# A change to a kernel

A Trainium2 kernel in raw Bass. Each change is traced through the code before it is run; then its result is given, and at the end why.

## The inputs

From the reference program:

~~~python
kernel_name = 'mk_macaron_d1_jaxref_r2_e80290'
_drawn_inputs = setup_inputs
def setup_inputs(seed: int=0):
    np.random.seed(seed)
    _w = jnp.asarray
    def _L0_attn_setup():
        import jax, jax.numpy as jnp
        import numpy as np
        N_HEAD = 16
        EPS = 1e-06
        def _linear_attention(q, k, v):
            B, H, D = (q.shape[1], q.shape[2], q.shape[3])
            def step(carry, qkv_t):
                S, z = carry
                qt, kt, vt = qkv_t
                S = S + kt[..., :, None] * vt[..., None, :]
                z = z + kt
                num = jnp.einsum('bhi,bhij->bhj', qt, S)
                den = jnp.sum(qt * z, axis=-1, keepdims=True)
                return ((S, z), num / (den + EPS))
            S0 = jnp.zeros((B, H, D, D), q.dtype)
            z0 = jnp.zeros((B, H, D), q.dtype)
            _, y = jax.lax.scan(step, (S0, z0), (q, k, v))
            return y
        key = jax.random.key(seed)
        k1, k2, k3 = jax.random.split(key, 3)
        B, T, C = (2, 1024, 512)
        x = jax.random.normal(k1, (B, T, C), dtype=jnp.float32)
        w_attn = jax.random.normal(k2, (C, 3 * C), dtype=jnp.float32) * 0.02
        w_proj = jax.random.normal(k3, (C, C), dtype=jnp.float32) * 0.02
        return {'x': x, 'w_attn': w_attn, 'w_proj': w_proj}
    _L0_attn_in = _L0_attn_setup()
    def _L0_ffn_setup():
        import jax, jax.numpy as jnp
        import numpy as np
        D_MODEL = 512
        M = 64
        INNER = 16
        key = jax.random.key(seed)
        ks = jax.random.split(key, 9)
        def init(k, shape, fan_in):
            bound = 1.0 / np.sqrt(fan_in)
            return jax.random.uniform(k, shape, jnp.float32, -bound, bound)
        x = jax.random.normal(ks[0], (16, 2048, D_MODEL), dtype=jnp.float32)
        Win = init(ks[1], (D_MODEL, M), D_MODEL)
        bin_ = init(ks[2], (M,), D_MODEL)
        W1 = init(ks[3], (M, INNER), 1)
        b1 = init(ks[4], (M, INNER), 1)
        W2 = init(ks[5], (M, INNER), INNER)
        b2 = init(ks[6], (M,), INNER)
        Wout = init(ks[7], (M, D_MODEL), M)
        bout = init(ks[8], (D_MODEL,), M)
        return {'x': x, 'Win': Win, 'bin_': bin_, 'W1': W1, 'b1': b1, 'W2': W2, 'b2': b2, 'Wout': Wout, 'bout': bout}
    _L0_ffn_in = _L0_ffn_setup()
    _d = {'L0_attn_x': _L0_attn_in['x'], 'L0_attn_w_attn': _L0_attn_in['w_attn'], 'L0_attn_w_proj': _L0_attn_in['w_proj'], 'L0_ffn_Win': _L0_ffn_in['Win'], 'L0_ffn_bin_': _L0_ffn_in['bin_'], 'L0_ffn_W1': _L0_ffn_in['W1'], 'L0_ffn_b1': _L0_ffn_in['b1'], 'L0_ffn_W2': _L0_ffn_in['W2'], 'L0_ffn_b2': _L0_ffn_in['b2'], 'L0_ffn_Wout': _L0_ffn_in['Wout'], 'L0_ffn_bout': _L0_ffn_in['bout']}
    _x0 = _d['L0_attn_x']
    _d['L0_attn_x'] = jax.random.normal(jax.random.fold_in(jax.random.key(seed), 1), (16, 1024, 512), dtype=_x0.dtype)
    del _x0
    return _d
def setup_inputs(seed=0):
    import zlib
    import numpy as np
    out = dict(_drawn_inputs(seed))
    spreads = {}
    factors = {'L0_ffn_bin_': 8.0}
    for name, (base, spread) in spreads.items():
        noise = np.random.default_rng([zlib.crc32(name.encode()), seed]).standard_normal(out[name].shape)
        drawn = base * np.exp(spread * noise) if base else spread * noise
        out[name] = jnp.asarray(drawn.astype(out[name].dtype))
    for name, factor in factors.items():
        out[name] = (out[name] * factor).astype(out[name].dtype)
    return out
~~~

## The kernel

This version passes the check below. Parts that the changes do not touch are left out, as marked.

~~~python
from contextlib import ExitStack
import concourse.bass as bass
from concourse import mybir
F32 = mybir.dt.float32
F32R = mybir.dt.float32r
ALU = mybir.AluOpType
ACT = mybir.ActivationFunctionType
P = 128
TILES = 4
BLK = P * TILES
SLOTS = 5
D = 32
KC = 4
M = 64
INNER = 16
HB = BLK // 2
# ... lines 17 to 22 stand in the diff
    def wait_ge(self, sem, value):
        if value > self.passed.get(id(sem), 0):
            self.passed[id(sem)] = value
            self.eng.wait_ge(sem, value)
def f32(ap):
    return ap.bitcast(F32)
def macaron_kernel(nc, x, w_attn, w_proj, Win, bin_, W1, b1, W2, b2, Wout, bout, out):
    B, T, C = x.shape
    NB = B * T // BLK
    PER = T // BLK
    assert C == 512 and W1.shape == (M, INNER) and T == 2 * BLK
    xv = x.rearrange("b t c -> (b t) c").rearrange("(k q p) c -> k p q c", q=TILES, p=P)
    ov = out.rearrange("b t c -> (b t) c").rearrange("(k q p) c -> k p q c", q=TILES, p=P)
    ctx = ExitStack()
    with ctx:
        def sb(name, shape, dt=F32):
            return ctx.enter_context(nc.sbuf_tensor(name, shape, dt))
        def sem(name):
# ... lines 41 to 48 stand in the diff
        w1c, b1c, w2c = sb("w1c", [P, INNER]), sb("b1c", [P, INNER]), sb("w2c", [P, INNER])
        binc, b2c = sb("binc", [P, 1]), sb("b2c", [P, 1])
        mhalf = sb("mhalf", [P, TILES])
        res = [sb(f"res{i}", [P, TILES, C]) for i in range(SLOTS)]
        xhat = [sb(f"xhat{i}", [P, C]) for i in range(4)]
        xh, xl = sb("xh", [P, KC, BLK], F32R), sb("xl", [P, KC, BLK], F32R)
        qT, kT = sb("qT", [P, 4, BLK]), sb("kT", [P, 4, BLK])
        v = sb("v", [P, TILES, C])
        A = sb("A", [P, 4, 4, P])
        ktok = [sb(f"ktok{i}", [P, C]) for i in range(2)]
# ... lines 59 to 68 stand in the diff
        mv = sb("mv", [P, 3, TILES, 2])
        rstd = sb("rstd", [P, 3, TILES])
        nmr = sb("nmr", [P, 3, TILES])
        zh, zl = sb("zh", [P, BLK], F32R), sb("zl", [P, BLK], F32R)
        bones_r = sb("bones_r", [P, P], F32R)
        bank = [ctx.enter_context(nc.psum_tensor(f"bank{i}", [P, 512], F32)) for i in range(8)]
        NUM = 4
        s_ld = [sem(f"s_ld{i}") for i in range(SLOTS)]
# ... lines 77 to 90 stand in the diff
            sem(f"s_{n}") for n in ("scan", "zc", "zq", "zh", "zl", "den", "rd", "rec", "qn"))
        s_pv, s_v, s_kt, s_ktok = (sem(f"s_{n}") for n in ("pv", "v", "kt", "ktok"))
        s_sc, s_am = ([sem(f"s_{n}{i}") for i in range(4)] for n in ("sc", "am"))
        s_ac = [sem(f"s_ac{i}") for i in range(2)]
        s_qS, s_num, s_yh, s_yl, s_up, s_S, s_po, s_x2 = (
            sem(f"s_{n}") for n in ("qS", "num", "yh", "yl", "up", "S", "po", "x2"))
        def mid(j):
            return 0 <= j < NB
        def last(j):
            return 0 <= j - 1 < NB
        def pre(j):
            return 0 <= j and j + 2 < NB
        def nxt(j):
            return 0 <= j and j + 1 < NB
        def nth_read(b, t):
            return 7 * (b // PER) + TILES * (b % PER) + t
        def nth_update(b, t):
            return 7 * (b // PER) + TILES * (b % PER) + t + 1
        def updates(b, t):
            return not (b % PER == PER - 1 and t == TILES - 1)
        def reads_none(b, t):
# ... lines 112 to 119 stand in the diff
                return s_hbout, 1
# ... lines 121 to 127 stand in the diff
                return s_S, nth_update(b, i)
            return {"den": s_rd, "v": s_v, "key": s_ktok, "xT": s_xTl, "y": s_x2}[kind], 4 * b + i + 1
        spot, came = {}, {}
        def give(ring, products):
            for n, (kind, b, i) in enumerate(products):
                k = ring[n % len(ring)]
                spot[kind, b, i] = k, came.get(k)
                came[k] = emptied(kind, b, i)
# ... lines 136 to 138 left out
        for j in range(NB + 2):
            def there(*products):
                return [(kind, b, i) for kind, b, i in products
                        if 0 <= b < NB and not (kind in ("c1", "o1") and b < 2) and not (kind == "xT" and b == 0)
                        and not (kind == "up" and not updates(b, i))]
            a, n, f = j - 1, j + 1, j + 2
            give(EARLY, there(("q", j, 0), ("q", j, 1), ("k", j, 0), ("k", j, 1), ("c0", a, 0), ("c0", a, 1), ("k", j, 2),
                              ("q", j, 3), ("c0", a, 2), ("den", j, 0), ("c0", a, 3), ("q", j, 2), ("den", j, 1),
# ... lines 147 to 162 stand in the diff
        ALL_SMALL = 16 * 10
        block = ctx.enter_context(nc.Block())
        @block.sync
        def _(eng):
            e = Waits(eng)
            def load(b):
                s = b % SLOTS
                if b >= SLOTS:
# ... lines 171 to 179 stand in the diff
                    eng.dma_start(dst[M * h:M * h + M, :], src).then_inc(s_small, 16)
            for h in range(2):
                eng.dma_start(binc[M * h:M * h + M, :], bin_.rearrange("(m a) -> m a", a=1)).then_inc(s_small, 16)
                eng.dma_start(b2c[M * h:M * h + M, :], b2.rearrange("(m a) -> m a", a=1)).then_inc(s_small, 16)
            eng.dma_start(z2[0:1, 1, :], bout.rearrange("(a n) -> a n", a=1)).then_inc(s_bout, 16)
            wa_v = w_attn.rearrange("(k p) n -> p k n", p=P)
            for n in (1, 0, 2):
                eng.dma_start(wa_st[n][:, :, :], wa_v[:, :, n * C:n * C + C]).then_inc(s_wa[n], 16)
# ... lines 188 to 191 left out
            for b in range(NB):
                e.wait_ge(s_fadd[0], 4 * b + TILES)
                s = b % SLOTS
                eng.dma_start(ov[b], res[s][:, :, :]).then_inc(s_st[s], 16)
                if b + SLOTS < NB:
                    load(b + SLOTS)
            for b in range(NB - SLOTS, NB):
                e.wait_ge(s_st[b % SLOTS], 16 * (b // SLOTS + 1))
        @block.gpsimd
        def _(eng):
            e = Waits(eng)
            eng.memset(ident[:, :], 0.0).then_inc(s_const, 1)
            eng.memset(tri[:, :], 1.0).then_inc(s_const, 1)
            eng.memset(bones[:, :], 0.0).then_inc(s_const, 1)
            eng.memset(S[:, :, :], 0.0).then_inc(s_const, 1)
            eng.memset(ones[:, :], 1.0).then_inc(s_const, 1)
            eng.memset(mhalf[:, :], -0.5).then_inc(s_const, 1)
            e.wait_ge(s_const, 1)
            eng.affine_select(out=ident[:, :], in_=ident[:, :], compare_op=ALU.not_equal, fill=1.0,
                              base=0, pattern=[[-1, P]], channel_multiplier=1).then_inc(s_const, 1)
            e.wait_ge(s_const, 2)
            eng.affine_select(out=tri[:, :], in_=tri[:, :], compare_op=ALU.is_ge, fill=0.0,
                              base=0, pattern=[[1, P]], channel_multiplier=-1).then_inc(s_const, 1)
            for h in range(4):
                e.wait_ge(s_const, 8 + h)
                eng.memset(bones[D * h:D * h + D, D * h:D * h + D], 1.0).then_inc(s_const, 1)
            def rstds(n, b):
                e.wait_ge(s_ag[n], 4 * b + TILES)
                e.wait_ge(s_xn[n], 4 * b)
                eng.tensor_scalar(nmr[:, n, :], mv[:, n, :, 1], LN_EPS, None, ALU.add).then_inc(s_ve[n], 1)
                e.wait_ge(s_ve[n], b + 1)
# ... lines 223 to 236 stand in the diff
                eng.tensor_tensor(r[:, t, :], r[:, t, :], hbout[:, :], ALU.add).then_inc(s_bias[half], 1)
            def zsum(b, g):
                z = z2[:, g % 2, :]
                e.wait_ge(s_scan, 4 * b + g + 1)
                e.wait_ge(s_elu[0], 4 * b + QPOS[g])
                eng.tensor_copy(zc[:, g:g + 1], z[:, BLK - 1:BLK]).then_inc(s_zc, 1)
                e.wait_ge(s_zc, 4 * b + g + 1)
                eng.tensor_tensor(z, qT[:, g, :], z, ALU.mult).then_inc(s_zq, 1)
            def zsplit(b, g):
                e.wait_ge(s_zh, 4 * b + g + 1)
                e.wait_ge(s_den, 4 * b + g)
                eng.tensor_tensor(zl[:, :], z2[:, g % 2, :], f32(zh[:, :]), ALU.subtract).then_inc(s_zl, 1)
            def qnorm(b, g, half):
                w = slice(half * HB, half * HB + HB)
                e.wait_ge(s_rec, 8 * b + 2 * g + half + 1)
                eng.tensor_tensor(qT[:, g, w], qT[:, g, w], z2[:, g % 2, w], ALU.mult).then_inc(s_qn, 1)
            def mask(b, t, h):
                e.wait_ge(s_const, 8)
# ... lines 255 to 260 stand in the diff
                for t in range(TILES):
                    bias(1, b, t)
            weights_lo(1)
            weights_lo(0)
            rstds(L2, 0)
            weights_lo(2)
            rstds(L2, 1)
# ... lines 268 to 318 left out
        def _(eng):
            e = Waits(eng)
            def copy(dst, src, done):
                eng.activation(dst, src, ACT.Copy).then_inc(done, 1)
            def normalise(n, b, t):
                e.wait_ge(s_nmr[n], b + 1)
                if n == L1 and b == 1:
                    e.wait_ge(s_ch[1], 4)
                if n == L2:
                    if b + 1 < NB:
                        e.wait_ge(s_ch[1], 4 * (b + 1) + 4)
                    e.wait_ge(s_ch[0], 4 * (b - 1))
                if n == L3:
                    e.wait_ge(s_xT, min(4 * (b + 1) + t + 1, 4 * NB))
                    e.wait_ge(s_ch[0], 4 * b)
                if n == L1 and b >= 2:
                    e.wait_ge(s_xT, 4 * (b - 2) + t + 1)
                    e.wait_ge(s_ch[0], 4 * (b - 2))
                eng.activation(xhat[t][:, :], res[b % SLOTS][:, t, :], ACT.Identity,
                               bias=nmr[:, n, t:t + 1], scale=rstd[:, n, t:t + 1]).then_inc(s_xn[n], 1)
            def chunk(half, b, c):
                o = c % 2
# ... lines 341 to 380 stand in the diff
                src = bank[spot["xT", b, t][0]][:, :].rearrange("p (c t) -> p c t", c=KC)
                copy(xh[:, :, t * P:t * P + P], src, s_xTh)
            def project(b, which, g):
                dst = (qT, kT)[which]
                k = spot["qk"[which], b, g][0]
                n = 4 * b + (g + 1 if which else QPOS[g])
                e.wait_ge(s_p[which], n)
                e.wait_ge(s_walo, WALO[which])
                e.wait_ge(s_kt, 4 * b)
                eng.activation(dst[:, g, :], bank[k][:, :], ACT.Relu, scale=-1.0).then_inc(s_relu[which], 1)
# ... lines 391 to 396 left out
            def den(b, g):
                e.wait_ge(s_den, 4 * b + g + 1)
                e.wait_ge(s_zl, 4 * b + g + 1)
                eng.activation(z2[:, g % 2, :], bank[spot["den", b, g][0]][:, :], ACT.Identity, bias=EPS).then_inc(s_rd, 1)
            def values(b, t):
                e.wait_ge(s_pv, 4 * b + t + 1)
                e.wait_ge(s_walo, WALO[2])
# ... lines 404 to 409 left out
            def key(b, t):
# ... lines 411 to 414 left out
                copy(ktok[t % 2][:, :], bank[spot["key", b, t][0]][:, :], s_ktok)
            def score(b, t, h):
                e.wait_ge(s_num, 4 * b + t)
                e.wait_ge(s_walo, 4)
                e.wait_ge(s_sc[h], 4 * b + t + 1)
                copy(A[:, h, :, :], bank[h][:, :].rearrange("p (g i) -> p g i", g=4), s_ac[h // 2])
# ... lines 421 to 439 stand in the diff
                for t in range(TILES):
# ... lines 441 to 465 stand in the diff
                normalise(L2, 0, t)
            for t in range(TILES):
                channels(0, t)
            e.wait_ge(s_wa[2], 16)
            copy(wa_h[:, :, 2 * C:], wa_st[2][:, :, :], s_whi)
            e.wait_ge(s_wp, 16)
            copy(wp_h[:, :, :], wp_st, s_whi)
            for j in range(NB + 2):
                lo, hi = (0 if last(j) else 1), (2 if pre(j) else 1)
                ff = last(j) or pre(j)
# ... lines 476 to 505 left out
                if last(j):
                    chunk(0, j - 1, 3)
                if pre(j):
                    normalise(L1, j + 2, 0)
                if mid(j):
                    project(j, 0, 2)
                    den(j, 1)
# ... lines 513 to 519 stand in the diff
                if mid(j):
                    project(j, 1, 3)
                    zsplit(j, 2)
                if pre(j):
                    chunk(1, j + 2, 0)
                    chunk(1, j + 2, 1)
                if mid(j):
                    values(j, 0)
                    den(j, 2)
                    key(j, 0)
                    zsplit(j, 3)
                    values(j, 1)
                if pre(j):
                    chunk(1, j + 2, 2)
                    chunk(1, j + 2, 3)
                if mid(j):
# ... lines 536 to 542 stand in the diff
                hid_all(0, 1, 2)
                if mid(j):
                    values(j, 2)
                    score(j, 0, 2)
                if nxt(j):
                    normalise(L2, j + 1, 2)
# ... lines 549 to 577 left out
                    score(j, 2, 2)
                hid_all(12, 13, 14, 15)
                if mid(j):
# ... lines 581 to 588 stand in the diff
                    ysplit(j, 3)
                    key(j, 3)
# ... lines 591 to 654 stand in the diff
                w = slice(t * P, t * P + P)
                lo_part(xl[:, :, w], bank[spot["xT", b, t][0]][:, :].rearrange("p (c t) -> p c t", c=KC),
                        xh[:, :, w], s_xTl)
            def project(b, which, g):
# ... lines 659 to 661 left out
                eng.scalar_tensor_tensor(dst[:, g, :], bank[spot["qk"[which], b, g][0]][:, :], 0.0, dst[:, g, :],
                                         ALU.max, ALU.add).then_inc(s_elu[which], 1)
            def zsum(b, g):
# ... lines 665 to 671 stand in the diff
                eng.tensor_tensor_scan(z2[:, g % 2, :], kT[:, g, :], kT[:, g, :], 0.0 if first else zc[:, g:g + 1],
                                       ALU.add, ALU.bypass).then_inc(s_scan, 1)
            def rec(b, g, half):
                w = slice(half * HB, half * HB + HB)
                e.wait_ge(s_rd, 4 * b + g + 1)
                eng.reciprocal(z2[:, g % 2, w], z2[:, g % 2, w]).then_inc(s_rec, 1)
            def mask(b, t, h):
                e.wait_ge(s_const, 8)
                e.wait_ge(s_num, 4 * b + t)
                e.wait_ge(s_walo, 4)
# ... lines 682 to 688 left out
            def update(b, t):
                src = bank[spot["up", b, t][0]][:, 0:P].rearrange("p (g n) -> p g n", g=4)
                e.wait_ge(s_up, nth_update(b, t))
                e.wait_ge(s_const, 4)
                e.wait_ge(s_qS, nth_read(b, t))
                e.wait_ge(s_S, nth_update(b, t) - 1)
                for h in range(4):
# ... lines 696 to 698 left out
                    else:
                        op = eng.tensor_tensor(S[d, :, d], src[d, :, :], S[d, :, d], ALU.add)
                    if h == 3:
                        op.then_inc(s_S, 1)
            def outer(b, t):
                r = res[b % SLOTS]
# ... lines 705 to 726 stand in the diff
                    stats_of_sum(L2, b, t)
                if b == 0:
                    for t in range(TILES):
                        channels(0, t)
            for j in range(NB + 2):
                lo, hi = (0 if last(j) else 1), (2 if pre(j) else 1)
                ff = last(j) or pre(j)
# ... lines 734 to 737 left out
                if pre(j):
                    stats(L1, j + 2, 0)
                    stats(L1, j + 2, 1)
# ... lines 741 to 744 left out
                if pre(j):
                    stats(L1, j + 2, 2)
# ... lines 747 to 795 stand in the diff
                    mask(j, 0, 1)
                hid_all(3)
# ... lines 798 to 806 left out
                    mask(j, 1, 1)
                hid_all(7)
# ... lines 809 to 816 stand in the diff
                if mid(j):
                    update(j, 1)
# ... lines 819 to 830 left out
                if mid(j):
                    update(j, 2)
# ... lines 833 to 840 stand in the diff
                    outer(j, 2)
                    ysplit(j, 3)
                if last(j):
                    ff_out(0, j - 1, 0)
                    ff_out(0, j - 1, 1)
                if pre(j):
                    ff_out(1, j + 2, 0)
# ... lines 848 to 861 left out
        def _(eng):
            e = Waits(eng)
            def take(kind, b, i):
                k, ready = spot[kind, b, i]
                if ready:
                    e.wait_ge(*ready)
                return bank[k]
# ... lines 869 to 876 left out
            def chunk(half, b, c):
                n = L1 if half else L3
                o = take(f"c{half}", b, c)
                e.wait_ge(s_const, 7)
                for t in range(TILES):
                    e.wait_ge(s_xn[n], 4 * b + t + 1)
                    op = eng.transpose(o[:, t * P:t * P + P], xhat[t][:, c * P:c * P + P], ident[:, :])
                op.then_inc(s_ch[half], 1)
            def ff_in(half, b, c):
                o = c % 2
                if c == 0:
# ... lines 888 to 913 stand in the diff
                e.wait_ge(s_const, 7)
                for c in range(KC):
                    op = eng.transpose(o[:, c * P:c * P + P], xhat[t][:, c * P:c * P + P], ident[:, :])
                op.then_inc(s_xT, 1)
            def project(b, which, g):
                o = take("qk"[which], b, g)
                col = which * C + g * P
                e.wait_ge(s_walo, WALO[which])
                e.wait_ge(s_xTl, 4 * b + TILES)
                split3(o[:, :], [(wa_h[:, c, col:col + P], wa_l[:, c, col:col + P], xh[:, c, :], xl[:, c, :])
                                 for c in range(KC)]).then_inc(s_p[which], 1)
            def den(b, g):
                o = take("den", b, g)
                e.wait_ge(s_zl, 4 * b + g + 1)
                e.wait_ge(s_bones, 1)
                eng.matmul(o[:, :], bones_r[:, :], zh[:, :], start=True, stop=False)
                eng.matmul(o[:, :], bones_r[:, :], zl[:, :], start=False, stop=True).then_inc(s_den, 1)
            def values(b, t, part):
                o = take("v", b, t) if part == 0 else bank[spot["v", b, t][0]]
                w = slice(t * P, t * P + P)
                e.wait_ge(s_walo, WALO[2])
# ... lines 935 to 938 left out
            def key(b, t):
                o = take("key", b, t)
                e.wait_ge(s_elu[1], 4 * b + 4)
                e.wait_ge(s_const, 7)
# ... lines 943 to 963 left out
            def attend(b, t):
                w = slice(t * P, t * P + P)
                num = bank[NUM]
                first = reads_none(b, t)
# ... lines 968 to 975 stand in the diff
                    e.wait_ge(s_S, nth_update(pb, pt))
                    for g in range(4):
# ... lines 978 to 998 left out
            def outer(b, t, part):
# ... lines 1000 to 1002 left out
                e.wait_ge(s_walo, 4)
                op = split3(o[:, :], [(yh[i][:, g, :], yl[i][:, g, :], wp_h[:, g, :], wp_l[:, g, :])
                                      for g in (2 * part, 2 * part + 1)], part == 0, part == 1)
                if part:
                    op.then_inc(s_po, 1)
            e.wait_ge(s_bout, 16)
            e.wait_ge(s_const, 5)
            o = take("bout", 0, 0)
            eng.matmul(o[:, :], ones[0:1, :], z2[0:1, 1, :], start=True, stop=True).then_inc(s_mbout, 1)
            for b in range(2):
                for c in range(KC):
                    chunk(1, b, c)
                    if c:
# ... lines 1016 to 1023 stand in the diff
            for j in range(NB + 2):
                is_mid, is_last, is_pre, is_nxt = mid(j), last(j), pre(j), nxt(j)
# ... lines 1026 to 1062 left out
                if is_pre:
                    ff_in(1, j + 2, 0)
                    ff_in(1, j + 2, 1)
                    chunk(1, j + 2, 2)
                    chunk(1, j + 2, 3)
                if is_mid:
                    scores(j, 0, 2)
                    key(j, 1)
                    den(j, 3)
# ... lines 1072 to 1082 stand in the diff
                    scores(j, 0, 3)
                    scores(j, 0, 1)
                    values(j, 3, 1)
# ... lines 1086 to 1092 left out
                if is_mid:
                    attend(j, 0)
                    update(j, 0)
# ... lines 1096 to 1103 stand in the diff
                    scores(j, 2, 0)
                    scores(j, 2, 1)
                    attend(j, 1)
# ... lines 1107 to 1121 left out
                if is_mid:
                    outer(j, 2, 0)
                    outer(j, 2, 1)
                    attend(j, 3)
# ... lines 1126 to 1144 stand in the diff
def kernel(**inputs):
    import numpy as _np
    import concourse.bacc as _bacc
# ... lines 1148 to 1161 left out
~~~

## The check

Each version is built for the chip and then run in the instruction-level simulator with its race detector on. The run must end, and the outputs must be finite and agree with the reference within bounds. A version can fail by a data race, a semaphore race, a deadlock, NaN or inf, wrong values, a read of memory that it has not written, or a refusal by the build. The simulator fills memory that was never written with NaN and refuses most reads of bytes that still belong to an earlier tile. The race detector takes semaphore waits and drains, with what follows from them, as order. Queue order serves between TensorE's matmuls and transposes, except in the row-tile case below; on another engine it does not order a compute instruction's write after an earlier compute instruction's read, whatever the distance. It also counts as data races, when nothing orders them, two engines on one PSUM bank and 32-partition quadrant, reads included; two matmuls from different row tiles of one tiling mode into one bank and quadrant; and two Pool instructions in which different Q7 cores both read or both write the same 16 partitions, the cores being counted from each operand's start partition. A wait on an engine's compute instruction covers its earlier compute instructions. Most reads of SBUF or PSUM bytes last written under another tensor's name are refused, padding included.

## Change 1, to the kernel above

~~~diff
--- before.py
+++ after.py
@@ -17,6 +17,7 @@
 LN_EPS, EPS = 1e-5, 1e-6
 L1, L3, L2 = 0, 1, 2
 QPOS = {0: 1, 1: 2, 3: 3, 2: 4}
+FTILE = (0, 2, 1, 3)
 class Waits:
     def __init__(self, eng):
         self.eng, self.passed = eng, {}
@@ -41,8 +42,8 @@
             return ctx.enter_context(nc.semaphore(name))
         wa_h, wa_l = sb("wa_h", [P, KC, 3 * C], F32R), sb("wa_l", [P, KC, 3 * C], F32R)
         wp_h, wp_l = sb("wp_h", [P, KC, C], F32R), sb("wp_l", [P, KC, C], F32R)
-        win = sb("win", [P, KC, P], F32R)
-        wo_h, wo_l = sb("wo_h", [P, C], F32R), sb("wo_l", [P, C], F32R)
+        win = sb("win", [P, KC, M])
+        wo = sb("wo", [P, C])
         hbout = sb("hbout", [P, C])
         ident, tri, bones = sb("ident", [P, P]), sb("tri", [P, P]), sb("bones", [P, P])
         ones = sb("ones", [1, P])
@@ -59,10 +60,10 @@
         S = sb("S", [P, 4, P])
         yh = [sb(f"yh{i}", [P, 4, P], F32R) for i in range(2)]
         yl = [sb(f"yl{i}", [P, 4, P], F32R) for i in range(2)]
-        ffs, fft = sb("ffs", [P, 2, HB]), sb("fft", [P, HB])
+        ffs = sb("ffs", [P, 2, HB])
+        xt = [sb(f"xt{i}", [P, BLK]) for i in range(2)]
         ffr = [sb(f"ffr{i}", [P, 2, HB]) for i in range(2)]
-        acc = sb("acc", [P, 2, HB])
-        gate = sb("gate", [P, 2, 2, HB], F32R)
+        acc = [sb(f"acc{i}", [P, 2, HB]) for i in range(2)]
         z2 = sb("z2", [P, 2, BLK])
         zc = sb("zc", [P, 4])
         st = sb("st", [P, 3, TILES, 6])
@@ -77,14 +78,14 @@
         s_st = [sem(f"s_st{i}") for i in range(SLOTS)]
         s_win, s_wo, s_small, s_bout, s_wp = (sem(f"s_{n}") for n in ("win", "wo", "small", "bout", "wp"))
         s_wa = [sem(f"s_wa{n}") for n in range(3)]
-        s_const, s_bones, s_whi, s_wlo, s_walo = (sem(f"s_{n}") for n in ("const", "bones", "whi", "wlo", "walo"))
+        s_const, s_bones, s_whi, s_walo = (sem(f"s_{n}") for n in ("const", "bones", "whi", "walo"))
         s_mbout, s_hbout = sem("s_mbout"), sem("s_hbout")
         s_bn, s_ag, s_ve, s_pw, s_nmr, s_xn = ([sem(f"s_{n}{i}") for i in range(3)]
                                                for n in ("bn", "ag", "ve", "pw", "nmr", "xn"))
-        s_ch, s_yhf, s_ylf, s_fi, s_ft, s_fs, s_bias, s_fo, s_fadd = (
+        s_ch, s_xt, s_fi, s_fs, s_bias, s_fo, s_fadd = (
             [sem(f"s_{n}{i}") for i in range(2)]
-            for n in ("ch", "yhf", "ylf", "fi", "ft", "fs", "bias", "fo", "fadd"))
-        s_hr, s_hm, s_gh, s_gl = (sem(f"s_{n}") for n in ("hr", "hm", "gh", "gl"))
+            for n in ("ch", "xt", "fi", "fs", "bias", "fo", "fadd"))
+        s_hr, s_hm = (sem(f"s_{n}") for n in ("hr", "hm"))
         s_xT, s_xTh, s_xTl = (sem(f"s_{n}") for n in ("xT", "xTh", "xTl"))
         s_p, s_relu, s_exp, s_elu = ([sem(f"s_{n}{i}") for i in range(2)] for n in ("p", "relu", "exp", "elu"))
         s_scan, s_zc, s_zq, s_zh, s_zl, s_den, s_rd, s_rec, s_qn = (
@@ -112,8 +113,6 @@
             return b % PER == 0 and t == 0
         def hid(j, i):
             return 16 * (j + 1) + i + 1
-        def gat(j, s):
-            return 2 * (j + 1) + s + 1
         EARLY, LATE = (0, 1, 2, 3, 5, 6, 7), (5, 6, 7)
         def emptied(kind, b, i):
             if kind == "bout":
@@ -121,7 +120,7 @@
             if kind in ("q", "k"):
                 return s_elu[kind == "k"], 4 * b + (QPOS[i] if kind == "q" else i + 1)
             if kind in ("c0", "c1"):
-                return s_ylf[kind == "c1"], 4 * b + i + 1
+                return s_xt[kind == "c1"], 4 * b + i + 1
             if kind in ("o0", "o1"):
                 return s_fadd[kind == "o1"], 4 * b + i + 1
             if kind == "up":
@@ -147,16 +146,14 @@
                               ("k", j, 3), ("v", j, 0), ("c1", f, 0), ("c1", f, 1), ("v", j, 1), ("den", j, 2),
                               ("key", j, 0), ("c1", f, 2), ("c1", f, 3)))
             before_scores[j] = [came.get(h) for h in range(4)]
-            give(LATE, there(("key", j, 1), ("den", j, 3), ("v", j, 2), ("v", j, 3), ("o0", j - 2, 2), ("xT", n, 0),
-                             ("xT", n, 1), ("up", j, 0), ("key", j, 2), ("o0", j - 2, 3), ("xT", n, 2), ("up", j, 1),
+            give(LATE, there(("key", j, 1), ("den", j, 3), ("o0", j - 2, 2), ("o0", j - 2, 3), ("v", j, 2), ("v", j, 3), ("xT", n, 0),
+                             ("xT", n, 1), ("up", j, 0), ("key", j, 2), ("xT", n, 2), ("up", j, 1),
                              ("y", j, 0), ("up", j, 1 + 1), ("y", j, 1), ("xT", n, 3), ("y", j, 2), ("key", j, 3),
-                             ("o0", a, 0), ("o0", a, 1), ("o1", f, 0), ("up", j, 3), ("o1", f, 1), ("y", j, 3),
+                             ("o0", a, 0), ("o0", a, 1), ("o1", f, 0), ("o1", f, 1), ("up", j, 3), ("y", j, 3),
                              ("o1", f, 2), ("o1", f, 3)))
             if mid(j):
                 for h in range(4):
                     came[h] = s_am[h] if h % 2 else s_ac[h // 2], 4 * j + TILES
-        win_st = ffr[0][:, 0, :].rearrange("p (k m) -> p k m", k=KC)
-        wo_st = z2[:, 0, :]
         wa_st = [qT, kT, v]
         wp_st = A[:, :, :, :].rearrange("p h g n -> p h (g n)")
         WALO = {1: 1, 0: 2, 2: 3}
@@ -171,9 +168,9 @@
                     e.wait_ge(s_st[s], 16 * (b // SLOTS))
                 eng.dma_start(res[s][:, :, :], xv[b]).then_inc(s_ld[s], 16)
             load(0)
-            eng.dma_start(win_st, Win.rearrange("(k p) m -> p k m", p=P)).then_inc(s_win, 16)
-            eng.dma_start(wo_st[0:M, :], Wout).then_inc(s_wo, 16)
-            eng.dma_start(wo_st[M:P, :], Wout).then_inc(s_wo, 16)
+            eng.dma_start(win[:, :, :], Win.rearrange("(k p) m -> p k m", p=P)).then_inc(s_win, 16)
+            eng.dma_start(wo[0:M, :], Wout).then_inc(s_wo, 16)
+            eng.dma_start(wo[M:P, :], Wout).then_inc(s_wo, 16)
             load(1)
             for dst, src in ((w1c, W1), (b1c, b1), (w2c, W2)):
                 for h in range(2):
@@ -223,14 +220,14 @@
                 eng.tensor_tensor(rstd[:, n, :], nmr[:, n, :], mhalf[:, :], ALU.pow).then_inc(s_pw[n], 1)
             def weights_lo(n):
                 if n == "p":
-                    e.wait_ge(s_whi, 6)
+                    e.wait_ge(s_whi, 4)
                     eng.tensor_tensor(wp_l[:, :, :], wp_st, f32(wp_h[:, :, :]), ALU.subtract).then_inc(s_walo, 1)
                 else:
                     w = slice(n * C, n * C + C)
-                    e.wait_ge(s_whi, 2 + WALO[n])
+                    e.wait_ge(s_whi, WALO[n])
                     eng.tensor_tensor(wa_l[:, :, w], wa_st[n][:, :, :], f32(wa_h[:, :, w]), ALU.subtract).then_inc(s_walo, 1)
-            def bias(half, b, t):
-                n = L1 if half else L3
+            def bias(half, b, i):
+                n, t = L1 if half else L3, FTILE[i]
                 e.wait_ge(s_xn[n], 4 * b + TILES)
                 e.wait_ge(s_hbout, 1)
                 r = res[b % SLOTS]
@@ -255,6 +252,7 @@
                 e.wait_ge(s_ac[h // 2], 4 * b + t + 1)
                 eng.tensor_tensor(A[:, h, :, :], A[:, h, :, :], tri[:, :].unsqueeze(1).to_broadcast([P, 4, P]),
                                   ALU.mult).then_inc(s_am[h], 1)
+            e.wait_ge(s_const, 12)
             rstds(L1, 0)
             rstds(L1, 1)
             for b in range(2):
@@ -341,40 +339,29 @@
                 e.wait_ge(s_ch[half], 4 * b + c + 1)
                 if c >= 2:
                     e.wait_ge(s_fi[half], 4 * b + c - 1)
-                elif half == 1 and b >= 2:
+                elif half:
                     e.wait_ge(s_fi[0], 4 * (b - 3) + c + 3)
-                    e.wait_ge(s_po, 4 * (b - 2))
-                elif half == 1 and b == 1:
-                    e.wait_ge(s_fi[1], c + 3)
-                elif half == 0:
-                    e.wait_ge(s_po, 4 * b + c + 3)
-                copy(yh[o][:, :, :], bank[spot[f"c{half}", b, c][0]][:, :].rearrange("p (g t) -> p g t", g=4), s_yhf[half])
-            def ff_shift(half, b):
+                    if 1 <= b <= 2:
+                        e.wait_ge(s_fi[1], 4 * (b - 1) + c + 3)
+                else:
+                    e.wait_ge(s_fi[1], min(4 * (b + 2) + c + 3, 4 * NB))
+                    e.wait_ge(s_fi[0], 4 * (b - 1) + c + 3)
+                copy(xt[o][:, :], bank[spot[f"c{half}", b, c][0]][:, :], s_xt[half])
+            def ff_bias(half, b):
                 e.wait_ge(s_fi[half], 4 * b + 4)
                 e.wait_ge(s_small, ALL_SMALL)
-                e.wait_ge(s_fs[0], 2 * b if half == 0 else 2 * (b - 2))
-                e.wait_ge(s_fs[1], 2 * b if half else 2 * min(b + 3, NB) - (0 if b + 3 > NB else 2))
-                for s in range(2):
-                    here, there_ = slice(M * s, M * s + M), slice(M - M * s, 2 * M - M * s)
-                    w = slice(HB * s, HB * s + HB)
-                    eng.activation(fft[here, :], bank[NUM][there_, w], ACT.Identity,
-                                   bias=binc[there_, 0:1]).then_inc(s_ft[half], 1)
+                side = 1 if half == 1 and b != 0 else 0
+                e.wait_ge(s_hr, hid(b if half == 0 else max(b, 1) - 3, 15))
+                eng.activation(ffs[:, side, :], bank[NUM][:, 0:HB], ACT.Identity, bias=binc[:, 0:1]).then_inc(s_fs[half], 1)
             def hidden(j, i, lo, hi):
                 if i == 0:
                     if hi == 2:
-                        e.wait_ge(s_fs[1], 2 * (j + 2) + 2)
+                        e.wait_ge(s_fs[1], j + 3)
                     if lo == 0:
-                        e.wait_ge(s_fs[0], 2 * (j - 1) + 2)
+                        e.wait_ge(s_fs[0], j)
                 e.wait_ge(s_hm, hid(j, i) - 2)
                 eng.activation(ffr[i % 2][:, lo:hi, :], ffs[:, lo:hi, :], ACT.Relu,
                                bias=b1c[:, i:i + 1], scale=w1c[:, i:i + 1]).then_inc(s_hr, 1)
-            def gates(j, lo, hi):
-                for s in range(2):
-                    here = slice(M * s, M * s + M)
-                    e.wait_ge(s_hm, hid(j, 15))
-                    e.wait_ge(s_fo[1], 4 * min(j + 2, NB))
-                    e.wait_ge(s_fo[0], 4 * (j - 1))
-                    copy(gate[here, lo:hi, s, :], acc[here, lo:hi, :], s_gh)
             def channels(b, t):
                 e.wait_ge(s_xT, 4 * b + t + 1)
                 e.wait_ge(s_pv, 4 * b)
@@ -421,19 +408,10 @@
             def ysplit(b, t):
                 o = t % 2
                 e.wait_ge(s_num, 4 * b + t + 1)
-                if t >= 2:
-                    e.wait_ge(s_po, 4 * b + t - 1)
-                else:
-                    e.wait_ge(s_fi[0], 4 * (b - 1) + t + 3)
-                    e.wait_ge(s_fi[1], min(4 * (b + 2) + t + 3, 4 * NB))
-                    e.wait_ge(s_po, 4 * b)
+                e.wait_ge(s_po, 4 * b + t - 1)
                 copy(yh[o][:, :, :], bank[NUM][:, :].rearrange("p (g i) -> p g i", g=4), s_yh)
             e.wait_ge(s_const, 12)
             copy(bones_r[:, :], bones[:, :], s_bones)
-            e.wait_ge(s_win, 16)
-            copy(win[:, :, 0:M], win_st, s_whi)
-            e.wait_ge(s_wo, 32)
-            copy(wo_h[:, :], wo_st, s_whi)
             e.wait_ge(s_mbout, 1)
             eng.activation(hbout[:, :], bank[spot["bout", 0, 0][0]][:, :], ACT.Copy, scale=0.5).then_inc(s_hbout, 1)
             for b in range(2):
@@ -441,25 +419,14 @@
                     normalise(L1, b, t)
                 for c in range(KC):
                     chunk(1, b, c)
-                e.wait_ge(s_fi[1], 4 * b + 4)
-                e.wait_ge(s_small, ALL_SMALL)
-                e.wait_ge(s_fs[1], 2 * b)
-                for s in range(2):
-                    here, there_ = slice(M * s, M * s + M), slice(M - M * s, 2 * M - M * s)
-                    w = slice(HB * s, HB * s + HB)
-                    eng.activation(fft[here, :], bank[NUM][there_, w], ACT.Identity,
-                                   bias=binc[there_, 0:1]).then_inc(s_ft[1], 1)
+                ff_bias(1, b)
             e.wait_ge(s_wa[1], 16)
             copy(wa_h[:, :, C:2 * C], wa_st[1][:, :, :], s_whi)
-            e.wait_ge(s_fs[1], 4)
+            e.wait_ge(s_fs[1], 2)
             for i in range(INNER):
                 e.wait_ge(s_hm, i - 1)
                 eng.activation(ffr[i % 2][:, :, :], ffs[:, :, :], ACT.Relu,
                                bias=b1c[:, i:i + 1], scale=w1c[:, i:i + 1]).then_inc(s_hr, 1)
-            for s in range(2):
-                here = slice(M * s, M * s + M)
-                e.wait_ge(s_hm, INNER)
-                copy(gate[here, :, s, :], acc[here, :, :], s_gh)
             e.wait_ge(s_wa[0], 16)
             copy(wa_h[:, :, 0:C], wa_st[0][:, :, :], s_whi)
             for t in range(TILES):
@@ -513,7 +480,7 @@
                 if pre(j):
                     normalise(L1, j + 2, 1)
                 if last(j):
-                    ff_shift(0, j - 1)
+                    ff_bias(0, j - 1)
                 if pre(j):
                     normalise(L1, j + 2, 2)
                     normalise(L1, j + 2, 3)
@@ -536,7 +503,7 @@
                     key(j, 1)
                     den(j, 3)
                 if pre(j):
-                    ff_shift(1, j + 2)
+                    ff_bias(1, j + 2)
                 if nxt(j):
                     normalise(L2, j + 1, 0)
                     normalise(L2, j + 1, 1)
@@ -581,8 +548,6 @@
                     score(j, 3, 2)
                     ysplit(j, 2)
                     score(j, 3, 0)
-                if ff:
-                    gates(j, lo, hi)
                 if nxt(j):
                     channels(j + 1, 3)
                 if mid(j):
@@ -591,64 +556,42 @@
         @block.vector
         def _(eng):
             e = Waits(eng)
-            def stats(n, b, t):
-                r = res[b % SLOTS]
+            def stats(n, b, i):
+                t, r = FTILE[i] if n == L2 else i, res[b % SLOTS]
                 if n == L1:
                     e.wait_ge(s_ld[b % SLOTS], 16 * (b // SLOTS + 1))
                 e.wait_ge(s_xn[n], 4 * b)
                 eng.bn_stats(st[:, n, t, :], r[:, t, :]).then_inc(s_bn[n], 1)
-                e.wait_ge(s_bn[n], 4 * b + t + 1)
+                e.wait_ge(s_bn[n], 4 * b + i + 1)
                 eng.bn_aggr(mv[:, n, t, :], st[:, n, t, :]).then_inc(s_ag[n], 1)
-                if t == TILES - 1:
+                if i == TILES - 1:
                     e.wait_ge(s_pw[n], b + 1)
                     e.wait_ge(s_ag[n], 4 * b + TILES)
                     eng.scalar_tensor_tensor(nmr[:, n, :], mv[:, n, :, 0], -1.0, rstd[:, n, :],
                                              ALU.mult, ALU.mult).then_inc(s_nmr[n], 1)
-            def stats_of_sum(n, b, t):
-                e.wait_ge(s_x2 if n == L3 else s_fadd[1], 4 * b + t + 1)
-                stats(n, b, t)
+            def stats_of_sum(n, b, i):
+                e.wait_ge(s_x2 if n == L3 else s_fadd[1], 4 * b + i + 1)
+                stats(n, b, i)
             def lo_part(dst, src, hi, done):
                 eng.tensor_tensor(dst, src, f32(hi), ALU.subtract).then_inc(done, 1)
-            def chunk(half, b, c):
-                o = c % 2
-                e.wait_ge(s_yhf[half], 4 * b + c + 1)
-                if c >= 2:
-                    e.wait_ge(s_fi[half], 4 * b + c - 1)
-                lo_part(yl[o][:, :, :], bank[spot[f"c{half}", b, c][0]][:, :].rearrange("p (g t) -> p g t", g=4),
-                        yh[o][:, :, :], s_ylf[half])
-            def ff_add(half, b):
-                e.wait_ge(s_ft[half], 2 * b + 2)
-                for s in range(2):
-                    here, w = slice(M * s, M * s + M), slice(HB * s, HB * s + HB)
-                    if half and b >= 2:
-                        e.wait_ge(s_hr, hid(b - 3, 15))
-                    if not half:
-                        e.wait_ge(s_hr, hid(b, 15))
-                    eng.tensor_tensor(ffs[here, 1 if half == 1 and b != 0 else 0, :], bank[NUM][here, w], fft[here, :],
-                                      ALU.add).then_inc(s_fs[half], 1)
             def hidden(j, i, lo, hi):
-                r = ffr[i % 2]
+                r, a = ffr[i % 2], acc[j % 2]
                 e.wait_ge(s_hr, hid(j, i))
                 if i == 0:
                     e.wait_ge(s_small, ALL_SMALL)
-                    e.wait_ge(s_gl, gat(j - 1, 1))
-                    eng.tensor_scalar(acc[:, lo:hi, :], r[:, lo:hi, :], w2c[:, 0:1], b2c[:, 0:1],
+                    e.wait_ge(s_fo[1], 4 * min(j + 1, NB) if j >= 1 else 0)
+                    e.wait_ge(s_fo[0], 4 * (j - 2))
+                    eng.tensor_scalar(a[:, lo:hi, :], r[:, lo:hi, :], w2c[:, 0:1], b2c[:, 0:1],
                                       ALU.mult, ALU.add).then_inc(s_hm, 1)
                 else:
                     e.wait_ge(s_hm, hid(j, i) - 1)
-                    eng.scalar_tensor_tensor(acc[:, lo:hi, :], r[:, lo:hi, :], w2c[:, i:i + 1], acc[:, lo:hi, :],
+                    eng.scalar_tensor_tensor(a[:, lo:hi, :], r[:, lo:hi, :], w2c[:, i:i + 1], a[:, lo:hi, :],
                                              ALU.mult, ALU.add).then_inc(s_hm, 1)
-            def gates(j, lo, hi):
-                for s in range(2):
-                    here, there_ = slice(M * s, M * s + M), slice(M - M * s, 2 * M - M * s)
-                    e.wait_ge(s_gh, gat(j, s))
-                    e.wait_ge(s_hm, hid(j, 15))
-                    lo_part(gate[there_, lo:hi, s, :], acc[here, lo:hi, :], gate[here, lo:hi, s, :], s_gl)
-            def ff_out(half, b, t):
-                r = res[b % SLOTS]
-                e.wait_ge(s_fo[half], 4 * b + t + 1)
-                e.wait_ge(s_bias[half], 4 * b + t + 1)
-                eng.scalar_tensor_tensor(r[:, t, :], bank[spot[f"o{half}", b, t][0]][:, :], 0.5, r[:, t, :],
+            def ff_out(half, b, i):
+                t, r = FTILE[i], res[b % SLOTS]
+                e.wait_ge(s_fo[half], 4 * b + i + 1)
+                e.wait_ge(s_bias[half], 4 * b + i + 1)
+                eng.scalar_tensor_tensor(r[:, t, :], bank[spot[f"o{half}", b, i][0]][:, :], 0.5, r[:, t, :],
                                          ALU.mult, ALU.add).then_inc(s_fadd[half], 1)
             def channels(b, t):
                 e.wait_ge(s_xTh, 4 * b + t + 1)
@@ -665,7 +608,6 @@
                 first = b % PER == 0
                 e.wait_ge(s_elu[1], 4 * b + g + 1)
                 e.wait_ge(s_qn, 8 * b + 2 * (g - 2) + 2)
-                e.wait_ge(s_wlo, 2)
                 e.wait_ge(s_mbout, 1)
                 if not first:
                     e.wait_ge(s_zc, 4 * (b - 1) + g + 1)
@@ -705,22 +647,14 @@
                 e.wait_ge(s_po, 4 * b + t + 1)
                 eng.tensor_tensor(r[:, t, :], bank[spot["y", b, t][0]][:, :], r[:, t, :], ALU.add).then_inc(s_x2, 1)
                 stats_of_sum(L3, b, t)
-            e.wait_ge(s_whi, 1)
-            lo_part(win[:, :, M:P], win_st, win[:, :, 0:M], s_wlo)
-            e.wait_ge(s_whi, 2)
-            lo_part(wo_l[:, :], wo_st, wo_h[:, :], s_wlo)
             for t in range(TILES):
                 stats(L1, 0, t)
             for b in range(2):
                 if b == 0:
                     for t in range(TILES):
                         stats(L1, 1, t)
-                for c in range(KC):
-                    chunk(1, b, c)
-                ff_add(1, b)
             for i in range(INNER):
                 hidden(-1, i, 0, 2)
-            gates(-1, 0, 2)
             for b in range(2):
                 for t in range(TILES):
                     ff_out(1, b, t)
@@ -747,49 +681,32 @@
                 if mid(j):
                     zsum(j, 0)
                     project(j, 1, 1)
-                if last(j):
-                    chunk(0, j - 1, 0)
                 if pre(j):
                     stats(L1, j + 2, 3)
-                if last(j):
-                    chunk(0, j - 1, 1)
                 if mid(j):
                     project(j, 1, 2)
                     zsum(j, 1)
                     project(j, 0, 3)
-                if last(j):
-                    chunk(0, j - 1, 2)
                 if mid(j):
                     rec(j, 0, 0)
-                if last(j):
-                    chunk(0, j - 1, 3)
                 if mid(j):
                     rec(j, 0, 1)
                     project(j, 0, 2)
                     rec(j, 1, 0)
                     zsum(j, 2)
                     rec(j, 1, 1)
-                if last(j):
-                    ff_add(0, j - 1)
                 if mid(j):
                     project(j, 1, 3)
                     zsum(j, 3)
-                if pre(j):
-                    chunk(1, j + 2, 0)
-                    chunk(1, j + 2, 1)
                 if mid(j):
                     rec(j, 2, 0)
                     rec(j, 2, 1)
-                if pre(j):
-                    chunk(1, j + 2, 2)
-                    chunk(1, j + 2, 3)
                 if mid(j):
                     rec(j, 3, 0)
                     rec(j, 3, 1)
-                if pre(j):
-                    ff_add(1, j + 2)
                 if 0 <= j - 2 < NB:
                     ff_out(0, j - 2, 2)
+                    ff_out(0, j - 2, 3)
                 hid_all(0, 1, 2)
                 if mid(j):
                     mask(j, 0, 3)
@@ -809,8 +726,6 @@
                 if mid(j):
                     ysplit(j, 0)
                     mask(j, 1, 3)
-                if 0 <= j - 2 < NB:
-                    ff_out(0, j - 2, 3)
                 if nxt(j):
                     channels(j + 1, 2)
                 hid_all(8)
@@ -833,8 +748,6 @@
                     ysplit(j, 2)
                     outer(j, 1)
                     mask(j, 3, 3)
-                if ff:
-                    gates(j, lo, hi)
                 if nxt(j):
                     channels(j + 1, 3)
                 if mid(j):
@@ -888,26 +801,28 @@
                     if half == 0:
                         e.wait_ge(s_yl, 4 * (b + 1))
                     elif b >= 2:
-                        e.wait_ge(s_fs[0], 2 * (b - 2))
+                        e.wait_ge(s_fs[0], b - 2)
                         e.wait_ge(s_yl, 4 * (b - 2))
                     else:
-                        e.wait_ge(s_fs[1], 2 * b)
+                        e.wait_ge(s_fs[1], b)
                     if half == 0 and b + 2 > NB - 1:
-                        e.wait_ge(s_fs[0], 2 * b)
-                e.wait_ge(s_wlo, 1)
-                e.wait_ge(s_ylf[half], 4 * b + c + 1)
-                eng.matmul(bank[NUM][:, :], win[:, c, :], yh[o][:, :, :].rearrange("p g t -> p (g t)"),
-                           start=c == 0, stop=False)
-                eng.matmul(bank[NUM][:, :], win[:, c, :], yl[o][:, :, :].rearrange("p g t -> p (g t)"),
-                           start=False, stop=c == KC - 1).then_inc(s_fi[half], 1)
-            def ff_out(half, b, t, of):
-                o = take(f"o{half}", b, t)
-                e.wait_ge(s_gl, gat(of, 1))
-                e.wait_ge(s_wlo, 2)
-                s, w = t // 2, slice(t % 2 * P, t % 2 * P + P)
-                side = 1 if half == 1 and b != 0 else 0
-                eng.matmul(o[:, :], gate[:, side, s, w], wo_h[:, :], start=True, stop=False)
-                eng.matmul(o[:, :], gate[:, side, s, w], wo_l[:, :], start=False, stop=True).then_inc(s_fo[half], 1)
+                        e.wait_ge(s_fs[0], b)
+                    if half == 1 and b == 2:
+                        e.wait_ge(s_fs[1], 2)
+                e.wait_ge(s_win, 16)
+                e.wait_ge(s_xt[half], 4 * b + c + 1)
+                for s in range(2):
+                    op = eng.matmul(bank[NUM][M * s:M * s + M, 0:HB], win[:, c, :], xt[o][:, s * HB:s * HB + HB],
+                                    start=c == 0, stop=c == KC - 1)
+                op.then_inc(s_fi[half], 1)
+            def ff_out(half, b, pair, of):
+                o = [take(f"o{half}", b, 2 * pair + s) for s in range(2)]
+                e.wait_ge(s_hm, hid(of, 15))
+                e.wait_ge(s_wo, 32)
+                side, w = 1 if half == 1 and b != 0 else 0, slice(pair * P, pair * P + P)
+                for s in range(2):
+                    here = slice(M * s, M * s + M)
+                    eng.matmul(o[s][:, :], acc[of % 2][here, side, w], wo[here, :], start=True, stop=True).then_inc(s_fo[half], 1)
             def channels(b, t):
                 o = take("xT", b, t)
                 e.wait_ge(s_xn[L2], 4 * b + t + 1)
@@ -968,8 +883,8 @@
                 if t:
                     e.wait_ge(s_yl, 4 * b + t)
                 else:
-                    e.wait_ge(s_fs[0], 2 * b)
-                    e.wait_ge(s_fs[1], min(2 * (b + 2) + 2, 2 * NB))
+                    e.wait_ge(s_fs[0], b)
+                    e.wait_ge(s_fs[1], min(b + 3, NB))
                     e.wait_ge(s_yl, 4 * b)
                 if not first:
                     pb, pt = (b, t - 1) if t else (b - 1, TILES - 1)
@@ -1016,8 +931,8 @@
                         ff_in(1, b, c - 1)
                 ff_in(1, b, KC - 1)
             for b in range(2):
-                for t in range(TILES):
-                    ff_out(1, b, t, -1)
+                for pair in range(2):
+                    ff_out(1, b, pair, -1)
                 if b == 0:
                     for t in range(TILES):
                         channels(0, t)
@@ -1072,11 +987,11 @@
                 if is_pre:
                     ff_in(1, j + 2, 2)
                     ff_in(1, j + 2, 3)
+                if 0 <= j - 2 < NB:
+                    ff_out(0, j - 2, 1, j - 1)
                 if is_mid:
                     values(j, 2, 0)
                     values(j, 3, 0)
-                if 0 <= j - 2 < NB:
-                    ff_out(0, j - 2, 2, j - 1)
                 if is_mid:
                     scores(j, 0, 0)
                     values(j, 2, 1)
@@ -1096,8 +1011,6 @@
                     scores(j, 1, 1)
                     key(j, 2)
                     scores(j, 1, 3)
-                if 0 <= j - 2 < NB:
-                    ff_out(0, j - 2, 3, j - 1)
                 if is_nxt:
                     channels(j + 1, 2)
                 if is_mid:
@@ -1126,19 +1039,15 @@
                     key(j, 3)
                 if is_last:
                     ff_out(0, j - 1, 0, j)
-                    ff_out(0, j - 1, 1, j)
                 if is_pre:
                     ff_out(1, j + 2, 0, j)
                 if is_mid and updates(j, 3):
                     update(j, 3)
-                if is_pre:
-                    ff_out(1, j + 2, 1, j)
                 if is_mid:
                     outer(j, 3, 0)
                     outer(j, 3, 1)
                 if is_pre:
-                    ff_out(1, j + 2, 2, j)
-                    ff_out(1, j + 2, 3, j)
+                    ff_out(1, j + 2, 1, j)
 _INS = ["L0_attn_x", "L0_attn_w_attn", "L0_attn_w_proj", "L0_ffn_Win", "L0_ffn_bin_", "L0_ffn_W1", "L0_ffn_b1",
         "L0_ffn_W2", "L0_ffn_b2", "L0_ffn_Wout", "L0_ffn_bout"]
 _OUTS = [((16, 1024, 512), "float32")]
~~~

### Trace

1. Hunks in order.
   - `FTILE=(0,2,1,3)` is added.
   - `win` becomes [P,KC,64] F32, and `wo` replaces `wo_h/wo_l`. `fft` and `gate` go, `xt[2]` comes, and `acc` is doubled.
   - `s_wlo,s_yhf,s_ylf,s_ft,s_gh,s_gl` go and `s_xt` comes.
   - `emptied` for c0/c1 becomes `s_xt`. In the LATE ring the o0 pair and `("o1",f,1)` move.
   - Win and Wout are loaded by DMA straight to their tensors.
   - Pool: the `s_whi` counts drop by 2, `bias` goes through FTILE, and a wait `s_const, 12` is added.
   - ScalarE: `chunk`, `ff_bias`, `hidden`, `ysplit` and the prologue change.
   - VectorE: `chunk`, `ff_add` and `gates` are removed; `stats`, `hidden` and `ff_out` change.
   - TensorE: `ff_in` becomes two column halves, `ff_out` two row halves, and the calls move.

2. Space per partition: win −1024, wo −2048, fft −1024, gate −4096, xt +4096, acc +2048. The net is −2048 bytes, so the tensors shrink.

3. Startup counts. The `s_whi` increments are now wa[1]=1, wa[0]=2, wa[2]=3, wp=4. `e.wait_ge(s_whi, WALO[n])` with {1:1,0:2,2:3} and 4 for "p" matches. `s_const` receives 6 memsets, 2 selects and 4 bones memsets, 12 in all, so Pool's new wait is reachable and all its increments precede it. `win` is read after `s_win, 16`. `wo` has two DMAs and its wait is 32, the full count. `zsum` lost `s_wlo, 2`, which guarded `wo_st` in z2; that alias is gone, and `s_mbout` still guards bout.

4. Token map. `ff_in` puts columns s*256..+256 of `xt` on partitions 64s..64s+63, columns 0:256 of bank 4. `ff_out` takes `acc[...][here, side, pair*128:+128]`, which is tile 2s+pair, under index i=2*pair+s. Hence i=0,1,2,3 gives tiles 0,2,1,3, equal to FTILE. `bias`, vector `ff_out` and L2 `stats` all use FTILE on the same i, and `s_bn` counts i. L2's `nmr` waits for all four aggregates, so the permuted order does not leak. `w1c`, `b1c`, `w2c`, `binc` and `b2c` are loaded on both halves.

5. Is the accumulation in bank 4 sound with two groups open? Each starts with `start=c == 0`. The Trainium skill's PSUM page states that the clear covers the bank times the quadrants written. s=0 writes quadrants 0–1 and s=1 quadrants 2–3, so neither clears the other. Both use all 128 rows, hence column tiles only, no row-tile conflict.

6. Bank 4 reuse, iteration j: ff_in(0,j-1), ff_bias, ff_in(1,j+2), ff_bias, attend(j).
   - ff_in(0,b) waits `s_yl, 4*(b+1)`, and yl follows the scalar `s_yh` copy, so both readers are done.
   - ff_in(1,b), b=3: `s_fs[0]` ≥ 1 is block 0's bias. b=2 has no half 0 before it; the added `s_fs[1], 2` covers block 1. b=1 waits `s_fs[1]` ≥ 1.
   - attend(b,0) waits `s_fs[0]` ≥ b and `s_fs[1]` ≥ min(b+3,NB), which are blocks b-1 and b+2.
   `s_fs` now steps once per block, and every constant was halved to suit.

7. `xt` reuse. For c≥2 the wait 4b+c-1 covers chunk c-2. Half 1, b=1, c=0 waits `s_fi[1]` ≥ 3 (block 0 chunk 2). b=2 waits 7+c. b=3 waits `s_fi[0]` ≥ c+3, block 0. Half 0, b=0 waits `s_fi[1]` ≥ 11+c, block 2. At b=NB-1 the min gives 4NB, and `s_fi[0]` 4(b-1)+c+3 covers the previous half 0. The increment is on the second matmul, so its wait covers the first too.

8. `ffs` reuse. ff_bias(0,b) runs in iteration b+1 and waits hid(b,15), the previous phase's last activation. ff_bias(1,2) waits hid(-1,15)=16. For b=0,1 hid(-2,15)=0 and sides 0 and 1 are fresh. `hidden(j,0)` waits `s_fs[1]` ≥ j+3 and `s_fs[0]` ≥ j, counts for blocks j+2 and j-1. ScalarE's own write-then-read is closed by those waits.

9. `acc[j%2]` reuse. j=1 overwrites j=-1's buffer (−1%2=1) after `s_fo[1]` ≥ 8, blocks 0 and 1. j=2 waits `s_fo[1]` ≥ 12, block 2. j=3 waits 16 and `s_fo[0]` ≥ 4, block 0. At j=NB the half-1 wait is capped at 4NB. ff_out(0,j-2,1,j-1) reads the other buffer while phase j writes, after `s_hm` ≥ hid(j-1,15).

10. Row tiles in `ff_out`: rows 0–63 and 64–127, both operands starting on the same partition, legal fp32. Could the pair share a bank? LATE products of a pair stand adjacent in the list, and the filter keeps them adjacent. For a full iteration: o0_2→7, o0_3→5, o0 a0→5, a1→6, o1_0→7, o1_1→5, o1_2→5, o1_3→6. The pair always differs. o1_1 and o1_2 share bank 5 across row tiles, but `take` waits `s_fadd` of o1_1 first. The ring of the first two blocks is left out; that line is not guessed at.

11. Does `s_fo` race? Both matmuls increment it, and vector waits 4b+1 for the first. The TensorE page states that matmuls complete in program order even when row-packed, so the first increment belongs to s=0. A detector that treats row tiles as unordered for semaphores too would object here; the stated exception is most directly about bank and quadrant conflicts, which step 10 excludes. This remains the main doubt.

12. Deadlock over the moved products. PE order key1, den3, o0 pair, v2, v3 matches the list. o0_3 needs key1 emptied by ScalarE, whose copy sits before ff_bias(1) and needs PE's earlier key1. v3 needs o0_2 emptied; vector `ff_out(0, j - 2, 2)` follows rec(3,1), which needs den3, already issued. xT0 needs o0_3, emptied right after. At the tail, o1_1 needs o0 a0 emptied, up3 needs a1, y3 needs o1_0; vector reads these in that order. Pool's placement of `bias(0,...)` is left out; the earlier vector read of index 3 rests on it.

13. Attention split. `ysplit` waits `s_po` ≥ 4b+t-1: t=0 gives 4b-1, the previous block's third outer; t=1 gives 4b, its fourth. Since yh/yl no longer serve the ffn, that is their whole reuse distance. The vector half comes after `s_yh`.

14. c banks now have only ScalarE as reader, and `s_xt` empties them. Removing the vector copies drops waits used for yl and fft, neither shared with other vector work.

15. Weighing: no printed line yields a fault. The riskiest new access is the row-half pair in `ff_out`, closed by adjacent ring slots and `take` on both banks. The residual risks are the semaphore order across row tiles and unprinted Pool placement. The forecast is a pass.

Verdict before the run: it passes the check (chance of passing: 77 in 100).

### Result

The version passed the check. It also gave the right result on a Trainium2 chip.

## Why change 1 passed

A near version failed with a data race:

~~~text
RaceCondition: Serialization hazard (Pool instruction with Q7 core 0 writing SBUF partitions 96-111 then Pool instruction with Q7 core 6 writing SBUF partitions 96-111): the earlier instruction is Pool instruction #17 and engine Pool is only synchronized with Pool instructions through #16 when the current instruction issues; two Q7 cores both reading, or both writing, the same 16 SBUF partitions at the same time can corrupt data and hang the Pool engine (seen on trn2 hardware). Make the Pool engine wait for the earlier instruction's completion before it issues the current one.
Earlier instruction:
[cut]
~~~

From that version to this one:

~~~diff
--- before.py
+++ after.py
@@ -147,5 +147,5 @@
                               ("key", j, 0), ("c1", f, 2), ("c1", f, 3)))
             before_scores[j] = [came.get(h) for h in range(4)]
-            give(LATE, there(("key", j, 1), ("den", j, 3), ("v", j, 2), ("v", j, 3), ("o0", j - 2, 2), ("o0", j - 2, 3), ("xT", n, 0),
+            give(LATE, there(("key", j, 1), ("den", j, 3), ("o0", j - 2, 2), ("o0", j - 2, 3), ("v", j, 2), ("v", j, 3), ("xT", n, 0),
                              ("xT", n, 1), ("up", j, 0), ("key", j, 2), ("xT", n, 2), ("up", j, 1),
                              ("y", j, 0), ("up", j, 1 + 1), ("y", j, 1), ("xT", n, 3), ("y", j, 2), ("key", j, 3),
@@ -253,4 +253,5 @@
                 eng.tensor_tensor(A[:, h, :, :], A[:, h, :, :], tri[:, :].unsqueeze(1).to_broadcast([P, 4, P]),
                                   ALU.mult).then_inc(s_am[h], 1)
+            e.wait_ge(s_const, 12)
             rstds(L1, 0)
             rstds(L1, 1)
@@ -987,9 +988,9 @@
                     ff_in(1, j + 2, 2)
                     ff_in(1, j + 2, 3)
+                if 0 <= j - 2 < NB:
+                    ff_out(0, j - 2, 1, j - 1)
                 if is_mid:
                     values(j, 2, 0)
                     values(j, 3, 0)
-                if 0 <= j - 2 < NB:
-                    ff_out(0, j - 2, 1, j - 1)
                 if is_mid:
                     scores(j, 0, 0)
~~~

The weak place is Pool's startup. The `bones` memset with `h = 3` starts at partition 96, so its Q7 core 0 writes partitions 96-111. The first `rstds` instruction writes `nmr[:, n, :]` over all partitions, where core 6 serves 96-111. The wait `8 + h` reaches only 11 before that last memset, and `s_ag[L1]` comes from VectorE `stats`, which for block 0 now raise it before any wait on Pool.

In the kernel before the change a chain ordered them: ScalarE's `e.wait_ge(s_const, 12)`, its `win` copy raising `s_whi`, VectorE's `e.wait_ge(s_whi, 1)` ahead of `stats`, then `s_ag`. The change deletes the `win` copy and that VectorE wait. The added `e.wait_ge(s_const, 12)` before `rstds(L1, 0)` replaces the chain.

The near version lacked the line. Its message gives core 0, then core 6, writing 96-111, with Pool synchronized only through #16 and the earlier instruction #17. The earlier one is the last memset, the only printed Pool instruction that starts at partition 96. The later one is the first `rstds` instruction, the next on Pool: the one after it waits `s_ve`, which covers the memset too. The deciding rule, that two cores may not write the same 16 partitions unordered, comes from the message; the GPSIMD page adds that consecutive Pool instructions are no barrier. The added line without the reordered `o0` products was not run.

The trace in hindsight. The forecast was right. It rested mainly on steps 3 to 12, whose counts and banks recount correctly: `s_const` totals 12, and for a full iteration the `ff_out` pairs fall in banks 7/5, 5/6, 7/5 and 5/6. Step 3 tested the new wait only for reachability and did not ask what it protects. Step 14 listed waits lost with removed VectorE work but omitted the prologue's `s_whi` wait, which had ordered Pool's memset; its "neither shared" is also loose for `yl`, which VectorE's `ysplit` still serves, a reuse that step 13 covers. So the real risk was never closed by name. The pass settles step 11's doubt over `s_fo` across row tiles, for the checker, and step 12's about Pool's `bias` placement, which rested on left-out lines. Step 10's doubt about the first blocks' left-out ring is settled likewise.

To carry over. When a change deletes startup copies and their waits, check whether those waits also ordered, through other engines, two Pool instructions whose operands start at different partitions and so use different Q7 cores on the same 16 partitions.
